# A change to a kernel

A Trainium2 kernel in raw Bass. Each change is traced through the code before it is run; then its result is given, and at the end why.

## The inputs

From the reference program:

~~~python
kernel_name = 'mk_prb_d1_jaxref_r4_9d6eb3'
_drawn_inputs = setup_inputs
def setup_inputs(seed: int=0):
    np.random.seed(seed)
    _w = jnp.asarray
    def _L0_attn_setup():
        import jax, jax.numpy as jnp
        import numpy as np
        N_HEAD = 16
        MA_K = 0.02
        LEAKY_SLOPE = 0.02
        NEG_INF = -1000000000.0
        def _heads(t, H):
            B, T, C = t.shape
            return t.reshape(B, T, H, C // H).transpose(0, 2, 1, 3)
        key = jax.random.key(seed)
        k1, k2, k3, k4 = jax.random.split(key, 4)
        B, T, C = (2, 512, 256)
        x = jax.random.normal(k1, (B, T, C), dtype=jnp.float32)
        s = 1.0 / np.sqrt(C)
        W_attn = jax.random.normal(k2, (C, 2 * C), dtype=jnp.float32) * s
        W_k2 = jax.random.normal(k3, (C, C), dtype=jnp.float32) * s
        W_proj = jax.random.normal(k4, (C, C), dtype=jnp.float32) * s
        return {'x': x, 'W_attn': W_attn, 'W_k2': W_k2, 'W_proj': W_proj}
    _L0_attn_in = _L0_attn_setup()
    def _L0_ffn_setup():
        import jax, jax.numpy as jnp
        import numpy as np
        DIM = 256
        def _reference_tuple_inner(x, W_r, W_k, W_v, mu_r, mu_k):
            B, T, C = x.shape
            x_prev = jnp.concatenate([jnp.zeros((B, 1, C), x.dtype), x[:, :-1, :]], axis=1)
            xr = mu_r * x + (1.0 - mu_r) * x_prev
            xk = mu_k * x + (1.0 - mu_k) * x_prev
            r = jax.nn.sigmoid(jnp.einsum('btc,dc->btd', xr, W_r))
            k = jnp.einsum('btc,dc->btd', xk, W_k)
            k_act = jnp.square(jax.nn.relu(k))
            out = r * jnp.einsum('btc,dc->btd', k_act, W_v)
            new_state = x[:, -1, :]
            return (out, new_state)
        key = jax.random.key(seed)
        ks = jax.random.split(key, 6)
        B, T, C = (8, 512, DIM)
        x = jax.random.normal(ks[0], (B, T, C), dtype=jnp.float32)
        s = 1.0 / np.sqrt(C)
        W_r = jax.random.uniform(ks[1], (C, C), jnp.float32, -s, s)
        W_k = jax.random.uniform(ks[2], (C, C), jnp.float32, -s, s)
        W_v = jax.random.uniform(ks[3], (C, C), jnp.float32, -s, s)
        mu_r = jax.random.uniform(ks[4], (C,), jnp.float32)
        mu_k = jax.random.uniform(ks[5], (C,), jnp.float32)
        return {'x': x, 'W_r': W_r, 'W_k': W_k, 'W_v': W_v, 'mu_r': mu_r, 'mu_k': mu_k}
    _L0_ffn_in = _L0_ffn_setup()
    _d = {'L0_attn_x': _L0_attn_in['x'], 'L0_attn_W_attn': _L0_attn_in['W_attn'], 'L0_attn_W_k2': _L0_attn_in['W_k2'], 'L0_attn_W_proj': _L0_attn_in['W_proj'], 'L0_ffn_W_r': _L0_ffn_in['W_r'], 'L0_ffn_W_k': _L0_ffn_in['W_k'], 'L0_ffn_W_v': _L0_ffn_in['W_v'], 'L0_ffn_mu_r': _L0_ffn_in['mu_r'], 'L0_ffn_mu_k': _L0_ffn_in['mu_k']}
    _x0 = _d['L0_attn_x']
    _d['L0_attn_x'] = jax.random.normal(jax.random.fold_in(jax.random.key(seed), 1), (4, 2048, 256), dtype=_x0.dtype)
    del _x0
    return _d
def setup_inputs(seed=0):
    import zlib
    import numpy as np
    out = dict(_drawn_inputs(seed))
    spreads = {}
    factors = {'L0_attn_W_k2': 64.0,
     'L0_ffn_W_r': 8.0,
     'L0_ffn_W_k': 8.0,
     'L0_ffn_W_v': 8.0,
     'L0_ffn_mu_r': 8.0,
     'L0_ffn_mu_k': 8.0,
     'L0_attn_W_attn': 8.0,
     'L0_attn_W_proj': 6.532}
    for name, (base, spread) in spreads.items():
        noise = np.random.default_rng([zlib.crc32(name.encode()), seed]).standard_normal(out[name].shape)
        drawn = base * np.exp(spread * noise) if base else spread * noise
        out[name] = jnp.asarray(drawn.astype(out[name].dtype))
    for name, factor in factors.items():
        out[name] = (out[name] * factor).astype(out[name].dtype)
    return out
~~~

## The kernel

This version passes the check below. Parts that the changes do not touch are left out, as marked.

~~~python
import concourse.bass as bass
from concourse import mybir
from contextlib import ExitStack
FP32 = mybir.dt.float32
BF16 = mybir.dt.bfloat16
ALU = mybir.AluOpType
ACT = mybir.ActivationFunctionType
AX = mybir.AxisListType
B, T, C = 4, 2048, 256
H = 16
D = C // H
P = 128
CB = C // P
CH = 512
# ... lines 15 to 17 left out
TPB = T // P
QH = 4
QPB = H // QH
NQ = B * QPB
# ... lines 22 to 30 left out
START = 16
# ... lines 32 to 45 left out
def project_stage(nc, ap, scr):
    with ExitStack() as ctx:
        def sb(name, shape, dt=FP32):
            return ctx.enter_context(nc.sbuf_tensor(name, shape, dt))
        def sem(name):
            return ctx.enter_context(nc.semaphore(name))
# ... lines 52 to 67 left out
        ident = sb("p_ident", [P, P])
# ... lines 69 to 82 left out
        bank = [ctx.enter_context(nc.psum_tensor(f"pbank{i}", [P, CH], FP32)) for i in range(8)]
# ... lines 84 to 131 left out
        with nc.Block() as block:
# ... lines 133 to 143 left out
            def _(pool):
                nc.gpsimd.memset(zrow[:, :], 0.0).then_inc(zeroed, 1)
                nc.gpsimd.memset(ident[:, :], 0.0).then_inc(consts, 1)
# ... lines 147 to 150 left out
                nc.gpsimd.affine_select(out=ident[:, :], in_=ident[:, :], compare_op=ALU.not_equal, fill=1.0,
# ... lines 152 to 174 left out
            def _(pe):
                pe.wait_ge(w_loaded, 16 * 7)
                pe.wait_ge(consts, 5)
                for i in range(3):
                    for k in range(CB):
                        for m in range(CB):
                            last = nc.tensor.transpose(bank[CB * i + k][:, P * m:P * (m + 1)],
                                                       w_ffn[i][:, m, P * k:P * (k + 1)], ident[:, :])
# ... lines 183 to 205 left out
        with nc.Block() as block:
            @block.vector
            def _(dve):
# ... lines 209 to 262 left out
                with dve.Fori(0, B - 1) as b:
# ... lines 264 to 266 left out
            def _(pe):
                def transpose_chunk(c, n):
                    pe.wait_ge(xn_done, START + n * TPC + TPC)
                    pe.wait_ge(relu_done, START + n * 2)
                    for k in range(CB):
                        for j in range(TPC):
                            last = nc.tensor.transpose(bank[k][:, P * j:P * (j + 1)],
                                                       xn[c % 2][:, j, P * k:P * (k + 1)], ident[:, :])
# ... lines 275 to 322 left out
                with pe.Fori(0, B - 1) as b:
# ... lines 324 to 326 left out
            def _(act):
# ... lines 328 to 363 left out
                with act.Fori(0, B - 1) as b:
# ... lines 365 to 367 left out
            def _(pool):
                with pool.Fori(0, B) as b:
                    for c in range(CPB):
                        n = b * CPB + c
                        pool.wait_ge(xn_done, START + n * TPC + TPC)
                        pool.wait_ge(v_stored[c % 2], START + (b * 2 + c // 2) * 16 * QPB)
# ... lines 374 to 391 left out
            def _(sp):
                def rows(dram, n):
                    return dram[at(n * CH, CH), :].rearrange("(j p) c -> p j c", p=P)
                with sp.Fori(0, B) as b:
                    for c in range(CPB):
# ... lines 397 to 401 left out
                        for qd in range(QPB):
                            sp.dma_start(scr.v[at(b * QPB + qd), ts, :].rearrange("a (j p) w -> p (a j) w", p=P),
# ... lines 404 to 408 left out
                        for m in range(4):
                            sp.wait_ge(low_done, START + n * 4 + m + 1)
                            dst = scr.q if m < 2 else scr.k
                            for half in range(2):
                                sp.dma_start(
                                    dst[at(b * QPB + 2 * (m % 2) + half), :, :, ts].rearrange("a s r t -> (a r) s t"),
# ... lines 415 to 419 left out
                for i in range(2):
                    sp.wait_ge(xn_stored[i], START + NC // 2 * 16)
                    sp.wait_ge(v_stored[i], START + NC // 2 * 16 * QPB)
# ... lines 423 to 426 left out
def attention_stage(nc, scr):
    NK = T // P
    BUFS = 3
# ... lines 430 to 451 left out
    with ExitStack() as ctx:
        def sb(name, shape, dt=FP32):
            return ctx.enter_context(nc.sbuf_tensor(name, shape, dt))
        def sem(name):
            return ctx.enter_context(nc.semaphore(name))
# ... lines 457 to 466 left out
        ident = sb("a_ident", [P, P], BF16)
# ... lines 468 to 489 left out
        with nc.Block() as block:
# ... lines 491 to 500 left out
            def _(pool):
                nc.gpsimd.memset(ident[:, :], 0.0).then_inc(consts, 1)
# ... lines 503 to 505 left out
                nc.gpsimd.affine_select(out=ident[:, :], in_=ident[:, :], compare_op=ALU.not_equal, fill=1.0,
# ... lines 507 to 511 left out
        def steps(eng, step):
            step(0, 0, True, False)
            with eng.Fori(0, (NQ - 1) // BUFS) as r:
                for s in range(1, BUFS + 1):
                    step(r, s, True, True)
            step(NQ // BUFS, NQ % BUFS, False, True)
        def filled(r, s):
            return r + s // BUFS + 1
        with nc.Block() as block:
            @block.sync
            def _(sp):
# ... lines 523 to 545 left out
                def step(r, s, more):
                    n = r * BUFS + s
                    sp.wait_ge(pv_done, START + (n - 1) * NB)
                    if more:
                        load(n + 1, (s + 1) % BUFS)
                    for c in range(CPB - 1):
                        store(n, c)
                    rows(n, s % BUFS)
                    store(n, CPB - 1)
# ... lines 555 to 557 left out
                with sp.Fori(0, (NQ - 1) // BUFS - 1) as r:
                    for s in range(1, BUFS + 1):
                        step(r, s, True)
                for s in range(1, BUFS + 1):
                    step((NQ - 1) // BUFS - 1, s, s < BUFS)
# ... lines 563 to 567 left out
            def _(pe):
                def peak(r, s, w):
# ... lines 570 to 577 left out
                    if diag:
                        last = nc.tensor.matmul(dst[:, wd - P:wd], ident[:, :], mask_qk[:, :], start=False, stop=True)
                    last.then_inc(peak_scored, 1)
                def turn(r, s):
# ... lines 582 to 586 left out
                    for i in range(NS):
                        last = nc.tensor.transpose(dst[0:NK * QH, P * i:P * (i + 1)], npart[:, i, :], ident[:, :])
                    last.then_inc(peak_scored, 1)
                def scores(r, s, b, half):
# ... lines 591 to 597 left out
                    for e in range(2):
# ... lines 599 to 601 left out
                        if diag:
                            last = nc.tensor.matmul(dst[:, e, 0:P], ident[:, :], mask_kq[:, :],
# ... lines 604 to 619 left out
                def step(r, s, peaks, main):
                    if peaks:
                        pe.wait_ge(q_loaded[s % BUFS], START + 16 * 2 * RQ * filled(r, s))
                    if not main:
                        for w in range(len(units)):
                            peak(r, s, w)
                        turn(r, s)
                        return
                    pe.wait_ge(m_loaded[(s - 1) % BUFS], START + 16 * NS * filled(r, s - 1))
                    pe.wait_ge(v_loaded[(s - 1) % BUFS], START + 16 * VQ * filled(r, s - 1))
                    done = 0
                    for b in range(NB):
                        todo = quota[b] - done if peaks else 0
                        gap = [todo // 3 + (todo % 3 > x) for x in range(3)]
                        for x in range(3):
                            if x < 2:
                                scores(r, s, b, x)
                            elif b > 0:
                                product(r, s, b - 1)
                            for _ in range(gap[x]):
                                peak(r, s, done)
                                done += 1
                        if peaks and b == turn_at:
                            turn(r, s)
                    product(r, s, NB - 1)
                pe.wait_ge(consts, BUFS + 7)
                steps(pe, step)
            @block.scalar
            def _(act):
                def step(r, s, peaks, main):
                    if not main:
                        return
                    m = r * BUFS + s - 1
                    for b, (c, j) in enumerate(blocks):
                        wd = CH - cut(c, j)
                        act.wait_ge(pv_done, START + m * NB + b - PAIRS + 1)
                        for half in range(2):
                            p = prob[(2 * (NB * (s - 1) + b) + half) % (2 * PAIRS)]
                            act.wait_ge(scored, START + m * 2 * NB + 2 * b + half + 1)
                            nc.scalar.activation(p[:, :, 0:wd], score[half][:, :, 0:wd], ACT.Exp,
                                                 scale=SCALE).then_inc(exp_done, 1)
                        if c and j == 0:
                            copy_sums(m, c - 1, b)
                    copy_sums(m, CPB - 1, NB)
# ... lines 664 to 667 left out
                steps(act, step)
            @block.vector
            def _(dve):
                def step(r, s, peaks, main):
                    if not peaks:
                        return
                    n = r * BUFS + s
                    for w, u in enumerate(units):
                        i, h, seg = u
                        dve.wait_ge(peak_scored, START + n * NU + w + 1)
                        if w == 0:
                            dve.wait_ge(nmax_done, START + n * 5)
                        nc.vector.tensor_reduce(pmax[:, NK * h + i, seg:seg + 1],
                                                slot[(NU * s + w) % SLOTS][:, 0:width(u)], AX.X,
                                                ALU.max).then_inc(peak_read, 1)
                    dve.wait_ge(peak_read, START + n * NU + NU - 1)
                    nc.vector.tensor_reduce(nmax[:, :], pmax[:, :, :], AX.X, ALU.max, negate=True
                                            ).then_inc(nmax_done, 1)
                    dve.wait_ge(nmax_done, START + n * 5 + 1)
                    nc.vector.tensor_copy(npart[:, 0, :], nmax[:, :]).then_inc(nmax_done, 1)
                    dve.wait_ge(nmax_done, START + n * 5 + 2)
                    nc.vector.tensor_tensor(nrest[:, :], nmax[:, :], npart[:, 0, :], ALU.subtract
                                            ).then_inc(nmax_done, 1)
                    dve.wait_ge(nmax_done, START + n * 5 + 3)
                    nc.vector.tensor_copy(npart[:, 1, :], nrest[:, :]).then_inc(nmax_done, 1)
                    dve.wait_ge(nmax_done, START + n * 5 + 4)
                    nc.vector.tensor_tensor(npart[:, 2, :], nrest[:, :], npart[:, 1, :], ALU.subtract
                                            ).then_inc(nmax_done, 1)
                    dve.wait_ge(peak_scored, START + n * NU + NU)
                    back = (s - 1) % BUFS
                    fills = r + (s - 1) // BUFS + 1
                    dve.wait_ge(m_loaded[back], START + 16 * NS * fills)
                    nc.vector.tensor_copy(mrow[:, :, :].rearrange("p s t -> p (s t)"),
                                          slot[(NU * s + NU - 1) % SLOTS][:, :].bitcast(BF16)[0:NK * QH, 0:NS * P]
                                          ).then_inc(peak_read, 1)
                dve.wait_ge(consts, BUFS + 7)
                steps(dve, step)
def mix_stage(nc, ap, scr):
    TILES = 2
    NI = TILES * B
    STEPS = TPB // TILES
    GH = P // D
    LOADS = 5 + GH
    with ExitStack() as ctx:
        def sb(name, shape, dt=FP32):
            return ctx.enter_context(nc.sbuf_tensor(name, shape, dt))
        def sem(name):
            return ctx.enter_context(nc.semaphore(name))
        w_proj = sb("w_proj", [P, CB, C])
        ident = sb("m_ident", [P, P])
        strict = sb("strict", [P, P])
        own = sb("own", [P, H])
        yraw = [sb(f"yraw{i}", [P, QPB, TILES * P]) for i in range(B)]
# ... lines 721 to 730 left out
        am = [sb(f"am{i}", [P, QPB, QH, P]) for i in range(2)]
        snew = [sb(f"snew{i}", [P, C]) for i in range(2)]
        y2t = [sb(f"y2t{i}", [P, QPB * P]) for i in range(2)]
# ... lines 734 to 737 left out
        abank = [ctx.enter_context(nc.psum_tensor(f"abank{i}", [P, QH, P], FP32)) for i in range(QPB)]
        ybank = ctx.enter_context(nc.psum_tensor("ybank", [P, CH], FP32))
        zbank = ctx.enter_context(nc.psum_tensor("zbank", [P, CH], FP32))
        obank = ctx.enter_context(nc.psum_tensor("obank", [P, QPB, P], FP32))
        kbank = ctx.enter_context(nc.psum_tensor("kbank", [P, CH], FP32))
        consts = sem("m_consts")
        zeroed = [sem(f"m_zeroed{i}") for i in range(B)]
        w_loaded = sem("m_w_loaded")
        loop_sems = []
        def loop_sem(name):
            loop_sems.append(sem(name))
            return loop_sems[-1]
        loaded = [loop_sem(f"m_loaded{i}") for i in range(B)]
        yt_done = loop_sem("m_yt")
        den_done = loop_sem("m_den")
        y_done = loop_sem("m_y")
        e_done = loop_sem("m_e")
        kt_done = loop_sem("m_kt")
        kat_done = loop_sem("m_kat")
        a_done = loop_sem("m_a")
        am_done = loop_sem("m_am")
        i_done = loop_sem("m_i")
        yi_done = loop_sem("m_yi")
        o_done = loop_sem("m_o")
        y2t_done = loop_sem("m_y2t")
        s_done = loop_sem("m_s")
        snew_done = loop_sem("m_snew")
        state_done = loop_sem("m_state")
        z_done = loop_sem("m_z")
        ysum_done = loop_sem("m_ysum")
        w_done = loop_sem("m_w")
        ysumt_done = loop_sem("m_ysumt")
        p_done = loop_sem("m_p")
        out_done = loop_sem("m_out")
        stored = [loop_sem(f"m_stored{i}") for i in range(2)]
        CONSTS = 5 + 4 + B
        with nc.Block() as block:
            @block.sync
            def _(sp):
                def load(r, b):
                    col = slice(r * TILES * P, (r + 1) * TILES * P) if isinstance(r, int) \
                        else bass.ds(r * (TILES * P), TILES * P)
                    row = r * (TILES * P) + b * T
                    def tokens(dram, first):
                        return dram[at(first, TILES * P), :].rearrange("(i p) c -> p i c", p=P)
                    sp.dma_start(yraw[b][:, :, :], scr.y[QPB * b:QPB * (b + 1), :, col].rearrange("q p t -> p q t")
                                 ).then_inc(loaded[b], 16)
                    sp.dma_start(ka[b][:, :, :], tokens(scr.ka, row)).then_inc(loaded[b], 16)
                    sp.dma_start(vnext[b][:, :, :], tokens(scr.xn, row + 1)).then_inc(loaded[b], 16)
                    sp.dma_start(qa[b][:, :, :], scr.qa[b, :, :, col].rearrange("k p t -> p k t")
                                 ).then_inc(loaded[b], 16)
                    for h in range(GH):
                        rows = slice(D * h, D * (h + 1))
                        sp.dma_start(qexp[b][rows, :, h, :], scr.qa[b, :, rows, col].rearrange("k p t -> p k t")
                                     ).then_inc(loaded[b], 16)
                    sp.dma_start(res[b][:, :, :], tokens(scr.res, row)).then_inc(loaded[b], 16)
                def store(r, k):
                    m = r * NI + k
                    row = (r * TILES + k // B) * P
                    sp.wait_ge(out_done, START + m + 1)
                    sp.dma_start(ap["out"][k % B, at(row, P), :], outt[k % 2][:, :]).then_inc(stored[k % 2], 16)
                for s in loop_sems:
                    sp.sem_inc(s, START)
                sp.dma_start(w_proj[:, :, :], ap["w_proj"].rearrange("(k p) n -> p k n", p=P)).then_inc(w_loaded, 16)
                for b in range(B):
                    sp.wait_ge(zeroed[b], 1)
                    load(0, b)
                with sp.Fori(0, STEPS - 1) as r:
                    for k in range(NI):
                        store(r, k)
                        if k >= NI - B:
                            load(r + 1, k % B)
                for k in range(NI):
                    store(STEPS - 1, k)
                for i in range(2):
                    sp.wait_ge(stored[i], START + STEPS * NI // 2 * 16)
            @block.tensor
            def _(pe):
                def span(k):
                    return slice(P * (k // B), P * (k // B + 1))
                def turn(r, k):
# ... lines 819 to 834 stand in the diff
                    for a in range(QPB):
                        pe.wait_ge(am_done, START + m * QPB - QPB + a + 1)
                        g, h0 = a * QH // GH, a * QH % GH
                        nc.tensor.matmul(abank[a][:, :, :], kat[k % 2][:, g, :],
                                         qexp[k % B][:, g, h0:h0 + QH, span(k)],
                                         start=True, stop=True).then_inc(a_done, 1)
                def carried(r, k):
                    m = r * NI + k
                    pe.wait_ge(state_done, START + m - B + 1)
                    pe.wait_ge(kat_done, START + m + 1)
                    pe.wait_ge(snew_done, START + m)
                    for g in range(CB):
                        last = nc.tensor.matmul(kbank[:, P * g:P * (g + 1)], qa[k % B][:, g, span(k)],
                                                state[k % B][:, P * g:P * (g + 1)], start=True, stop=True)
                    last.then_inc(i_done, 1)
                def apply(r, k):
                    m = r * NI + k
                    pe.wait_ge(y2t_done, START + m)
                    pe.wait_ge(e_done, START + m + 1)
                    pe.wait_ge(am_done, START + m * QPB + QPB)
                    for a in range(QPB):
                        for j in range(QH):
                            last = nc.tensor.matmul(obank[PAD * j:PAD * (j + 1), a, :], e[k % 2][:, QH * a + j, :],
                                                    am[k % 2][:, a, j, :], start=True, stop=True)
                    last.then_inc(o_done, 1)
                def turn_back(r, k):
                    m = r * NI + k
                    pe.wait_ge(y2t_done, START + m + 1)
                    pe.wait_ge(ysumt_done, START + m)
                    for q in range(QPB):
                        last = nc.tensor.transpose(zbank[:, P * q:P * (q + 1)], y2t[k % 2][:, P * q:P * (q + 1)],
                                                   ident[:, :])
                    last.then_inc(z_done, 1)
                def update(r, k, more):
                    m = r * NI + k
                    pe.wait_ge(yi_done, START + m + 1)
                    pe.wait_ge(kat_done, START + m + 1 + more)
                    for g in range(CB):
                        last = nc.tensor.matmul(kbank[:, C + P * g:C + P * (g + 1)],
# ... lines 874 to 880 stand in the diff
                        last = nc.tensor.transpose(
# ... lines 882 to 913 stand in the diff
                nc.gpsimd.memset(strict[:, :], 1.0).then_inc(consts, 1)
                nc.gpsimd.memset(own[:, :], 1.0).then_inc(consts, 1)
                for i in range(2):
                    nc.gpsimd.memset(e[i][:, :, :], 0.0).then_inc(consts, 1)
                pool.wait_ge(consts, 5)
                nc.gpsimd.affine_select(out=ident[:, :], in_=ident[:, :], compare_op=ALU.not_equal, fill=1.0,
                                        base=0, pattern=[[-1, P]], channel_multiplier=1).then_inc(consts, 1)
                nc.gpsimd.affine_select(out=strict[:, :], in_=strict[:, :], compare_op=ALU.is_gt, fill=0.0,
                                        base=0, pattern=[[1, P]], channel_multiplier=-1).then_inc(consts, 1)
                rows = own[:, :].rearrange("p (g h) -> p g h", g=CB)
                nc.gpsimd.affine_select(out=rows, in_=rows, compare_op=ALU.is_ge, fill=0.0,
                                        base=0, pattern=[[0, CB], [-D, GH]], channel_multiplier=1).then_inc(consts, 1)
                pool.wait_ge(consts, 8)
                nc.gpsimd.affine_select(out=rows, in_=rows, compare_op=ALU.is_ge, fill=0.0,
                                        base=D - 1, pattern=[[0, CB], [D, GH]],
                                        channel_multiplier=-1).then_inc(consts, 1)
                for b in range(B):
                    nc.gpsimd.memset(state[b][:, :], 0.0).then_inc(consts, 1)
                for b in (2, 3):
                    nc.gpsimd.memset(qexp[b][:, :, :, :], 0.0).then_inc(zeroed[b], 1)
                def error(r, k):
                    m = r * NI + k
                    pool.wait_ge(loaded[k % B], START + r * (16 * LOADS) + 16 * LOADS)
                    pool.wait_ge(y_done, START + m + 1)
                    pool.wait_ge(s_done, START + m - 1)
                    nc.gpsimd.tensor_tensor(e[k % 2][:, :, 0:D], y[k % 2][:, :, :],
                                            vnext[k % B][:, k // B, :].rearrange("p (h d) -> p h d", d=D),
                                            ALU.subtract).then_inc(e_done, 1)
                def keep(r, k):
                    m = r * NI + k
                    pool.wait_ge(i_done, START + m + 1)
                    pool.wait_ge(snew_done, START + m + 1)
                    nc.gpsimd.tensor_tensor(state[k % B][:, :], state[k % B][:, :], snew[k % 2][:, :],
                                            ALU.add).then_inc(state_done, 1)
                pool.wait_ge(consts, CONSTS)
                error(0, 0)
                with pool.Fori(0, STEPS - 1) as r:
                    for k in range(NI):
                        error(r + (k + 1) // NI, (k + 1) % NI)
                        keep(r, k)
                for k in range(NI):
                    if k < NI - 1:
                        error(STEPS - 1, k + 1)
                    keep(STEPS - 1, k)
            @block.scalar
            def _(act):
                def turned(r, k):
                    m = r * NI + k
                    act.wait_ge(kt_done, START + m + 1)
                    act.wait_ge(a_done, START + m * QPB - QPB)
                    nc.scalar.activation(kat[k % 2][:, :, :].rearrange("p g t -> p (g t)"), kbank[:, 0:C],
                                         ACT.Copy).then_inc(kat_done, 1)
                def back(r, k):
                    m = r * NI + k
                    act.wait_ge(o_done, START + m + 1)
                    act.wait_ge(z_done, START + m - 1)
                    nc.scalar.activation(y2t[k % 2][:, :], obank[:, :, :].rearrange("p q t -> p (q t)"),
                                         ACT.Copy).then_inc(y2t_done, 1)
                def both(r, k):
                    m = r * NI + k
                    act.wait_ge(w_done, START + m + 1)
# ... lines 975 to 990 stand in the diff
                    m = r * NI + k
                    dve.wait_ge(yt_done, START + m + 1)
                    sums = ybank[:, :].rearrange("p (h w) -> p h w", w=PAD)
                    nc.vector.reciprocal(den[k % 2][:, :], sums[:, :, D]).then_inc(den_done, 1)
                    dve.wait_ge(den_done, START + m + 1)
                    dve.wait_ge(yi_done, START + m - 1)
                    dve.wait_ge(e_done, START + m - 1)
                    nc.vector.tensor_tensor(y[k % 2][:, :, :], sums[:, :, 0:D],
                                            den[k % 2][:, :].unsqueeze(2).to_broadcast([P, H, D]),
                                            ALU.mult).then_inc(y_done, 1)
                def masks(r, k):
                    m = r * NI + k
                    dve.wait_ge(o_done, START + m - 1)
                    for a in range(QPB):
                        dve.wait_ge(a_done, START + m * QPB + a + 1)
                        nc.vector.tensor_tensor(am[k % 2][:, a, :, :], abank[a][:, :, :],
                                                strict[:, :].unsqueeze(1).to_broadcast([P, QH, P]),
                                                ALU.mult).then_inc(am_done, 1)
                def carried(r, k):
                    m = r * NI + k
                    dve.wait_ge(i_done, START + m + 1)
                    dve.wait_ge(y_done, START + m + 1)
                    dve.wait_ge(ysum_done, START + m - 1)
                    nc.vector.tensor_tensor(yi[k % 2][:, :, :], kbank[:, 0:C].rearrange("p (h d) -> p h d", d=D),
                                            y[k % 2][:, :, :], ALU.add).then_inc(yi_done, 1)
                def total(r, k):
                    m = r * NI + k
                    dve.wait_ge(z_done, START + m + 1)
                    dve.wait_ge(yi_done, START + m + 1)
                    dve.wait_ge(w_done, START + m - 1)
# ... lines 1021 to 1027 stand in the diff
                    nc.vector.tensor_tensor(snew[k % 2][:, :].rearrange("p (h d) -> p h d", d=D),
# ... lines 1029 to 1057 stand in the diff
    scr = Scratch(nc)
    project_stage(nc, ap, scr)
    attention_stage(nc, scr)
    mix_stage(nc, ap, scr)
_INS = ['L0_attn_x', 'L0_attn_W_attn', 'L0_attn_W_k2', 'L0_attn_W_proj', 'L0_ffn_W_r', 'L0_ffn_W_k',
        'L0_ffn_W_v', 'L0_ffn_mu_r', 'L0_ffn_mu_k']
_OUTS = [((B, T, C), 'float32')]
def kernel(**inputs):
    import numpy as _np
    import concourse.bacc as _bacc
    from concourse import mybir as _mybir
    from concourse.bass_utils import run_bass_kernel_spmd as _run
    nc = _bacc.Bacc("TRN2", target_bir_lowering=False, num_devices=1)
    arrays, args = {}, []
    for name in _INS:
        a = _np.ascontiguousarray(inputs[name])
        arrays[f"in_{name}_dram"] = a
        args.append(nc.dram_tensor(f"in_{name}_dram", a.shape, _mybir.dt.from_np(a.dtype), kind="ExternalInput").ap())
    for i, (shape, dtype) in enumerate(_OUTS):
        dt = _mybir.dt.from_np(_np.dtype(dtype))
        args.append(nc.dram_tensor(f"out_{i}_dram", shape, dt, kind="ExternalOutput").ap())
    build(nc, *args)
    r = _run(nc, [arrays], core_ids=[0])
    got = tuple(r.results[0][f"out_{i}_dram"] for i in range(len(_OUTS)))
    return got[0]
~~~

## The check

Each version is built for the chip and then run in the instruction-level simulator with its race detector on. The run must end, and the outputs must be finite and agree with the reference within bounds. A version can fail by a data race, a semaphore race, a deadlock, NaN or inf, wrong values, a read of memory that it has not written, or a refusal by the build. The simulator fills memory that was never written with NaN and refuses most reads of bytes that still belong to an earlier tile.

## Change 1, to the kernel above

~~~diff
--- before.py
+++ after.py
@@ -819,16 +819,16 @@
                     m = r * NI + k
                     b = k % B
                     pe.wait_ge(loaded[b], START + r * (16 * LOADS) + 16 * LOADS)
-                    pe.wait_ge(out_done, START + m - 1)
-                    for q in range(QPB):
-                        last = nc.tensor.transpose(ybank[:, P * q:P * (q + 1)], yraw[b][:, q, span(k)], ident[:, :])
-                    last.then_inc(yt_done, 1)
                     pe.wait_ge(yi_done, START + m)
                     pe.wait_ge(snew_done, START + m - 1)
                     for g in range(CB):
                         last = nc.tensor.transpose(kbank[:, P * g:P * (g + 1)], ka[b][:, k // B, P * g:P * (g + 1)],
                                                    ident[:, :])
                     last.then_inc(kt_done, 1)
+                    pe.wait_ge(out_done, START + m - 2)
+                    for q in range(QPB):
+                        last = nc.tensor.transpose(ybank[:, P * q:P * (q + 1)], yraw[b][:, q, span(k)], ident[:, :])
+                    last.then_inc(yt_done, 1)
                 def inner(r, k):
                     m = r * NI + k
                     pe.wait_ge(kat_done, START + m + 1)
@@ -874,7 +874,7 @@
                                                 ka[k % B][:, k // B, P * g:P * (g + 1)],
                                                 e[k % 2][:, GH * g:GH * (g + 1), 0:D], start=True, stop=True)
                     last.then_inc(s_done, 1)
-                def project(r, k, more):
+                def turn_sum(r, k):
                     m = r * NI + k
                     pe.wait_ge(ysum_done, START + m + 1)
                     for g in range(CB):
@@ -882,32 +882,42 @@
                             zbank[:, P * g:P * (g + 1)],
                             ysum[k % 2][:, GH * g:GH * (g + 1), :].rearrange("p h d -> p (h d)"), ident[:, :])
                     last.then_inc(w_done, 1)
+                def project(r, k, ahead):
+                    m = r * NI + k
                     pe.wait_ge(ysumt_done, START + m + 1)
-                    pe.wait_ge(y_done, START + m + 1 + more)
+                    pe.wait_ge(y_done, START + m + 1 + ahead)
                     for g in range(CB):
                         last = nc.tensor.matmul(ybank[:, 0:C], ysumt[k % 2][:, g, :], w_proj[:, g, :],
                                                 start=(g == 0), stop=(g == CB - 1))
                     last.then_inc(p_done, 1)
-                def step(r, last):
+                def step(r, first, last):
                     for k in range(NI):
-                        more = not (last and k == NI - 1)
+                        after = not (last and k == NI - 1)
+                        before = not (first and k == 0)
                         r1, k1 = r + (k + 1) // NI, (k + 1) % NI
+                        r0, k0 = r + (k - 1) // NI, (k - 1) % NI
                         carried(r, k)
                         apply(r, k)
-                        if more:
+                        if after:
                             turn(r1, k1)
+                        if before:
+                            turn_sum(r0, k0)
+                        if after:
+                            inner(r1, k1)
                         turn_back(r, k)
-                        if more:
-                            inner(r1, k1)
-                        update(r, k, more)
-                        project(r, k, more)
+                        update(r, k, after)
+                        if before:
+                            project(r0, k0, 1 + after)
                 pe.wait_ge(consts, CONSTS)
                 pe.wait_ge(w_loaded, 16)
                 turn(0, 0)
                 inner(0, 0)
-                with pe.Fori(0, STEPS - 1) as r:
-                    step(r, False)
-                step(STEPS - 1, True)
+                step(0, True, False)
+                with pe.Fori(1, STEPS - 1) as r:
+                    step(r, False, False)
+                step(STEPS - 1, False, True)
+                turn_sum(STEPS - 1, NI - 1)
+                project(STEPS - 1, NI - 1, 0)
             @block.gpsimd
             def _(pool):
                 nc.gpsimd.memset(ident[:, :], 0.0).then_inc(consts, 1)
@@ -975,16 +985,19 @@
                     act.wait_ge(p_done, START + m - 1)
                     nc.scalar.activation(ysumt[k % 2][:, :, :].rearrange("p g t -> p (g t)"), zbank[:, 0:C],
                                          ACT.Copy).then_inc(ysumt_done, 1)
-                def step(r, last):
+                def step(r, first, last):
                     for k in range(NI):
-                        back(r, k)
                         if not (last and k == NI - 1):
                             turned(r + (k + 1) // NI, (k + 1) % NI)
-                        both(r, k)
+                        if not (first and k == 0):
+                            both(r + (k - 1) // NI, (k - 1) % NI)
+                        back(r, k)
                 turned(0, 0)
-                with act.Fori(0, STEPS - 1) as r:
-                    step(r, False)
-                step(STEPS - 1, True)
+                step(0, True, False)
+                with act.Fori(1, STEPS - 1) as r:
+                    step(r, False, False)
+                step(STEPS - 1, False, True)
+                both(STEPS - 1, NI - 1)
             @block.vector
             def _(dve):
                 def attention(r, k):
@@ -1021,7 +1034,7 @@
                     nc.vector.tensor_tensor(ysum[k % 2][:, :, :],
                                             zbank[:, :].rearrange("p (h w) -> p h w", w=PAD)[:, :, 0:D],
                                             yi[k % 2][:, :, :], ALU.add).then_inc(ysum_done, 1)
-                def finish(r, k):
+                def own_blocks(r, k):
                     m = r * NI + k
                     dve.wait_ge(s_done, START + m + 1)
                     dve.wait_ge(state_done, START + m - 1)
@@ -1029,29 +1042,33 @@
                                             kbank[:, C:2 * C].rearrange("p (h d) -> p h d", d=D),
                                             own[:, :].unsqueeze(2).to_broadcast([P, H, D]),
                                             ALU.mult).then_inc(snew_done, 1)
+                def finish(r, k):
+                    m = r * NI + k
                     dve.wait_ge(p_done, START + m + 1)
                     dve.wait_ge(stored[k % 2], START + (r * (NI // 2) + k // 2) * 16)
                     nc.vector.tensor_tensor(outt[k % 2][:, :], ybank[:, 0:C], res[k % B][:, k // B, :],
                                             ALU.add).then_inc(out_done, 1)
-                def step(r, last):
+                def step(r, first, last):
                     for k in range(NI):
-                        more = not (last and k == NI - 1)
                         r1, k1 = r + (k + 1) // NI, (k + 1) % NI
                         carried(r, k)
-                        if more:
+                        if not (last and k == NI - 1):
                             attention(r1, k1)
+                            masks(r1, k1)
+                        own_blocks(r, k)
                         total(r, k)
-                        if more:
-                            masks(r1, k1)
-                        finish(r, k)
+                        if not (first and k == 0):
+                            finish(r + (k - 1) // NI, (k - 1) % NI)
                 for b in (0, 1):
                     nc.vector.memset(qexp[b][:, :, :, :], 0.0).then_inc(zeroed[b], 1)
                 dve.wait_ge(consts, CONSTS)
                 attention(0, 0)
                 masks(0, 0)
-                with dve.Fori(0, STEPS - 1) as r:
-                    step(r, False)
-                step(STEPS - 1, True)
+                step(0, True, False)
+                with dve.Fori(1, STEPS - 1) as r:
+                    step(r, False, False)
+                step(STEPS - 1, False, True)
+                finish(STEPS - 1, NI - 1)
 def build(nc, x, w_attn, w_k2, w_proj, w_r, w_k, w_v, mu_r, mu_k, out):
     ap = dict(x=x, w_attn=w_attn, w_k2=w_k2, w_proj=w_proj, w_r=w_r, w_k=w_k, w_v=w_v,
               mu_r=mu_r, mu_k=mu_k, out=out)
~~~

### Trace

1. The diff, in order.
 - PE `turn`: the kbank transposes (`kt_done`) move ahead of the ybank transposes (`yt_done`); the ybank wait goes from `out_done, START + m - 1` to `START + m - 2`.
 - PE `project` splits into `turn_sum` (ysum to zbank, `w_done`) and `project` (ysumt to ybank[:, 0:C], `p_done`); `more` becomes `ahead` in the `y_done` wait.
 - PE `step`: `turn_sum` and `project` run for tile m-1 inside step m; `inner` precedes `turn_back`; first and last rounds are peeled, with a tail.
 - ACT `step`: turned(m+1), both(m-1), back(m); tail both.
 - DVE: `finish` splits into `own_blocks` (kbank to snew) and `finish` (ybank to outt). Order is carried(m), attention(m+1), masks(m+1), own_blocks(m), total(m), finish(m-1); tail finish.

2. Numbers. B = 4, TILES = 2, so NI = 8; TPB = 16, so STEPS = 8. Tiles m = 0..63. The loops are step(0), Fori(1, 7) for r = 1..6, step(7). At r = 1, k = 0, r0 = 0 and k0 = 7, so the lagging tile is 7. At r = 0, k = 0, r0 = -1 is computed but guarded by `before`. SP and Pool keep their old loops over the same 64 tiles. Counts agree.

3. kbank, one bank shared by columns 0:C and C:2C. Step m: carried(m) on PE waits `kat_done` m+1 (ACT read done) and `snew_done` START+m (own_blocks(m-1) done). turn(m+1) waits `yi_done` START+m+1 (DVE carried(m) done) and `snew_done` START+m. update(m) waits `kat_done` m+2, hence after turned(m+1). own_blocks(m) waits `s_done` m+1, and the next PE write, carried(m+1), waits `snew_done` START+m+1. Closed by these waits.

4. zbank. turn_sum(m-1) writes after `ysum_done` START+m, which is total(m-1). both(m-1) reads after `w_done` START+m. turn_back(m) waits `ysumt_done, START + m`, so that read is over. total(m) waits `z_done` m+1. Every handover carries a wait, the tail's turn_sum(63) included (`ysum_done` START+64).

5. obank, abank and the two-slot buffers. apply(m) waits `y2t_done` START+m. inner(m+1) waits `am_done` START+4m+a+1, which is masks(m). kat[(m+1)%2] is rewritten after `a_done` START+4m, which is inner(m-1). am[(m+1)%2] is rewritten after `o_done` START+m, which is apply(m-1). ysum[m%2] is rewritten after `w_done` START+m-1, turn_sum(m-2). ysumt for tile m-1 is rewritten after `p_done` START+m-2, project(m-3). snew waits `state_done` START+m-1. All hold with the new lag.

6. Could the lag deadlock? In step m PE needs total(m-1), from DVE step m-1, for turn_sum; that total needs turn_back(m-1), already issued. ACT turned(m+1) needs `kt_done`, issued before PE inner(m+1). back(m) follows both(m-1), whose `w_done` comes from turn_sum(m-1), ahead of turn_back(m) on PE. own_blocks(m) needs update(m), and finish(m-1) needs project(m-1), both after masks(m+1), whose `a_done` PE has issued by then. No cycle.

7. Loads. load(r+1, b) follows `out_done` of tile (r, 4+b), whose finish now comes one step later. turn(r+1, 0) runs in step (r, 7) and needs finish(r, 4), run in step (r, 5). turn(r+1, 3) runs in step (r+1, 2) and needs finish(r, 7), run in step (r+1, 0). finish still follows every other reader of its buffers through `p_done`. No stall and no overwrite.

8. ybank in a middle trip. PE order: turn(m+1) write, project(m-1) write, turn(m+2) write. project(m-1) waits `y_done` START+(m-1)+1+2 = START+m+2, so attention(m+1) has read. turn(m+2) waits `out_done` START+m, given by finish(m-1). Thus finish(m-1) is over before turn(m+2), and project(m) comes later still. In the loop, it is turn's `out_done` wait that separates one finish from the next project.

9. What replaces that wait where there is no turn? At m = 63 `after` is False. project(62) overwrites what finish(61) reads. Step 63's update(63) waits `yi_done` START+64, from DVE carried(63), which follows finish(61) on the DVE queue. ScalarE/VectorE queues are strict FIFO; here only an earlier read must be over. That case at least has a chain through DVE order.

10. The tail: project(63) writes `ybank[:, 0:C]`; finish(62) reads `ybank[:, 0:C]`. DVE order in step 63 is carried(63), own_blocks(63), total(63), finish(62), then finish(63). PE order is update(63), project(62), turn_sum(63), project(63). project(63) waits `ysumt_done` START+64 and `y_done` START+64. `ysumt_done` comes from both(63), which waits `w_done` START+64 and `p_done` START+62. `w_done` comes from turn_sum(63), which waits `ysum_done` START+64. That is total(63), which stands before finish(62) on DVE. `y_done` START+64 is attention(63), earlier yet.

11. Does any other path lead from finish(62) to project(63)? finish(62) increments only `out_done` to START+63. On PE only `turn` waits on `out_done`, and the last turn is turn(63), asking START+61. After finish(62) DVE issues only finish(63), which itself needs project(63). SP's store uses `out_done`, but PE waits on nothing from `stored`. No path exists.

12. In the old order the corresponding last project(63) waited, through `ysumt_done`, on total(63), which DVE issued after finish(62). The new order puts finish(62) after total(63), and so that chain is gone.

13. Timing: finish(62) starts after `p_done` START+63 and also waits for `stored[0]`, START + 31*16, a DRAM store. turn_sum(63) and both(63) proceed meanwhile. PE may therefore write the bank while DVE reads it, or before, in which case tile 62 would get tile 63's projection. The PSUM page names such a same-bank pair a collision.

14. Ranking: the unordered ybank pair in the tail is present on every schedule as a missing edge, and nothing earlier fails. Wrong values are a possible consequence, but the race detector should report the pair. Forecast: a data race on ybank between project(63) and finish(62).

Verdict before the run: it fails with a data race (chance of passing: 6 in 100).

### Result

The version failed with a data race.

~~~text
PsumBankConflict: PSUM bank conflict (core 0): PE WRITE(ybank) and the earlier DVE READ(ybank) both use PSUM bank 4, partitions 0-31, and nothing orders them: the earlier instruction is DVE instruction #3755 and engine PE is only synchronized with DVE instructions through #3754.
Prior Instruction I-15792 : DVE TensorTensor wait:S[m_stored0]>=512 out=[dt.float32@outt0_set:[[256, 128], [1, 256]]] in=[dt.float32@ybank_set:[[512, 128], [1, 256]], dt.float32@mres2_set+256:[[512, 128], [1, 256]]] op=AluOpType.add  update:S[m_out]++1
Current Instruction I-14440 :  PE Matmult wait:S[m_y]>=80 out=[dt.float32@ybank_set:[[512, 128], [1, 256]]] in=[dt.float32@w_proj_set:[[512, 128], [1, 256]], dt.float32@ysumt1_set:[[256, 128], [1, 128]]] start_tensor_calc=True stop_tensor_calc=False tile_size=(128, 128) tile_position=(0, 0) 
~~~

## Trying a fix

Step 10 found it. Prior #3755, with outt0, mres2+256 and m_stored0>=512 (16 + 31*16), is finish(62); the current Matmult, with ysumt1 and m_y>=80 (16 + 64), is project(63). PE is synchronized through #3754, total(63). `project` must wait for the preceding `finish`.

~~~diff
--- before.py
+++ after.py
@@ -887,4 +887,5 @@
                     pe.wait_ge(ysumt_done, START + m + 1)
                     pe.wait_ge(y_done, START + m + 1 + ahead)
+                    pe.wait_ge(out_done, START + m)
                     for g in range(CB):
                         last = nc.tensor.matmul(ybank[:, 0:C], ysumt[k % 2][:, g, :], w_proj[:, g, :],
~~~

For project(63) the wait asks START + 63, which finish(62) supplies, so the bank is read before it is rewritten. Earlier projects ask the count that `turn` already asked in the same step; project(62) gains a direct edge from finish(61). finish(m-1) needs only project(m-1) and an older store, so no cycle appears. No count or allocation changes. The remaining risk is another fault that the first report hid; kbank, zbank and the reused buffers appear ordered. Chance of passing: 93 in 100.

The patched version passed the check.

The run confirms that one added wait orders project(63) after finish(62); the patched version was not run on a chip. It cures the fault and keeps the whole change, giving up only the tail overlap that was the fault. For earlier tiles the wait adds no new order. "finish(m-1) needs only project(m-1) and an older store" names its waits; on DVE it also follows total(m), which needs turn_back(m), issued before project(m-1).

## Why change 1 failed

The rule is in the code: `project` overwrites `ybank[:, 0:C]`, so `finish` of the tile before must have read it. In the kernel before the change DVE issued total(63) after finish(62), and project(63) waited for total(63), so the pair was ordered.

A chip could be harmed (not run): finish(62) may be held by a store while PE goes on. The Trainium skill's PSUM page says that a TensorE write meeting a VectorE read in one bank and quadrant raises an error and corrupts the read; a write that comes first would give tile 62 the wrong projection.

The trace in hindsight. The forecast was right. Steps 10 and 11 decided it, and step 12 rightly names the protection lost. The result bears out step 14's expectation that the race detector reports the pair; the timing that step 13 describes is not run on a chip. The last sentence of step 8 is too narrow: the `yi_done` waits of turn(m+2) and update(m+1) also place project(m) after finish(m-1), because DVE issues carried(m+1) after finish(m-1). Step 9 uses that same chain only for project(62). No step rested on left-out lines. The trace named no second fault, and the patched version passed without one showing.

To carry over. When a pipelined loop is delayed by one tile and given a tail, check each rewrite of a shared buffer in the tail for a wait, or a chain of waits and queue order, that covers the previous tile's reader, since the in-loop instructions that carried that order may not be issued there.
